# A change to a kernel

A Trainium2 kernel in raw Bass for eight cores. Each change is traced through the code before it is run; then its result is given, and at the end why.

## The inputs

From the reference program:

~~~python
kernel_name = 'mk_dlrm_tower_d1_rec_r8_d5b4e5'
~~~

The reference program's inputs, by name, type and shape, before any split over the cores:

~~~text
dense_ctx: float32 [2048, 16]
ids: int32 [2048, 32]
tbl_0: float32 [1000, 32]
tbl_1: float32 [1000, 32]
tbl_2: float32 [1000, 32]
tbl_3: float32 [125000, 32]
tbl_4: float32 [1000, 32]
tbl_5: float32 [125000, 32]
tbl_6: float32 [1000, 32]
tbl_7: float32 [12500, 32]
tbl_8: float32 [1000, 32]
tbl_9: float32 [125000, 32]
tbl_10: float32 [12500, 32]
tbl_11: float32 [12500, 32]
tbl_12: float32 [125000, 32]
tbl_13: float32 [1000, 32]
tbl_14: float32 [12500, 32]
tbl_15: float32 [125000, 32]
tbl_16: float32 [125000, 32]
tbl_17: float32 [12500, 32]
tbl_18: float32 [1250, 32]
tbl_19: float32 [125000, 32]
tbl_20: float32 [1250, 32]
tbl_21: float32 [12500, 32]
tbl_22: float32 [12500, 32]
tbl_23: float32 [1000, 32]
tbl_24: float32 [1250, 32]
tbl_25: float32 [1250, 32]
tbl_26: float32 [1000, 32]
tbl_27: float32 [1250, 32]
tbl_28: float32 [1000, 32]
tbl_29: float32 [1000, 32]
tbl_30: float32 [1250, 32]
tbl_31: float32 [1000, 32]
W_top1: float32 [145, 512]
b_top1: float32 [512]
W_top2: float32 [512, 256]
b_top2: float32 [256]
W_top3: float32 [256, 1]
L0_rec_W0: float32 [128, 1024]
L0_rec_b0: float32 [128]
L0_rec_W1: float32 [128, 2048]
L0_rec_b1: float32 [128]
L0_rec_W2: float32 [1, 2048]
L0_rec_b2: float32 [1]
~~~

## The kernel

This version passes the check below. Parts that the changes do not touch are left out, as marked.

~~~python
import numpy as np
import concourse.bass as bass
from concourse import mybir
from contextlib import ExitStack
F32 = mybir.dt.float32
F32R = mybir.dt.float32r
I32 = mybir.dt.int32
ALU = mybir.AluOpType
ACT = mybir.ActivationFunctionType
AX = mybir.AxisListType
CORES = 8
B, F, D = 2048 // CORES, 32, 32
O = 128
H = O // 2
DENSE, HID1, HID2 = 16, 512, 256
T = 512
SB = T // D
NQ = B // SB
QUAD = 4
NK = NQ // QUAD
REP = 128 // F
ROT_PAIRS = F // REP // 2
GATHERS = SB * F // 128
SHIFT_S, SHIFT_HALF = 4, F // 2
SHIFT0 = [t % 4 + SHIFT_HALF * (t // 4) for t in range(2 * ROT_PAIRS)]
ROT = 2 * ROT_PAIRS
W0_TILES, W1_TILES, W2_TILES = 4, 16, QUAD
W1_SPLIT = W1_TILES // 2 + 2
AHEAD = 2
ALL_SPLIT_FROM, LATE_HI_STEP, LATE_LO_STEP = 14, 11, 12
OWN_STEP, DENSE_STEP = 3, 14
PICKED = [None, 0, 1, ROT // 2, 2, 3]
PICKS = len(PICKED)
PICKED_CHUNKS = 2
ALONE = QUAD + 2
W = GATHERS * D
LAYER1 = [("L1", u, half, 0) for u in range(ROT_PAIRS) for half in range(2)]
STREAM = LAYER1[0:4] + [("L0", 0, 0, 2)] + LAYER1[4:6] + [("L0", 1, 0, 2)] + LAYER1[6:8]
FIRST_STREAMS = {0: LAYER1[0:4] + [("L0", 0, 0, 1)] + LAYER1[4:6] + [("L0", 1, 0, 1)] + LAYER1[6:8],
                 1: (LAYER1[0:4] + [("L0", 0, 0, 1), ("L0", 1, 0, 1)] + LAYER1[4:6] + [("L0", 0, 0, 2), LAYER1[6],
                     ("L0", 1, 0, 2), LAYER1[7]])}
def forms_of(entry):
    kind, u, half, _ = entry
    return "split" if kind == "L1" and half == 1 and u >= 1 else "whole"
P_RING, PART_RING = 8, 4
X_RING, XG_RING, XQ_RING, XREP_RING, DIRECT_RING = 3, 4, 3, 2, 3
LOW_BACK, FIRST_LOW_BACK, FIRST_STEPS = 2, 1, 3
AT_Z0, AT_Z1 = 3, 6
AT_H1LO = {q: 9 if q + AHEAD < NQ else 7 for q in range(1, NQ)}
AT_V = {q: 9 if q + AHEAD < NQ else 7 for q in range(1, NQ - 1)}
LAST_Z2_BY_ACT, LAST_Z2_BY_DVE = (0, 1), (2, 3)
AT_X_MAIN = {(0, 7): 1, (1, 6): 2, (1, 11): 3, **{(q, 9): q + AHEAD for q in range(2, NQ - AHEAD)}}
FIRST_Z0, FIRST_Z1 = {0: 8, 1: 7}, {1: 2}
AT_SPREAD = (0, 8)
Z2_PRODUCT, Z2_SUM, Z2_OUT = (1, 3), (1, 5), (1, 6)
W1_PARTS, W2_PARTS = (0, 1), (0, 7)
TOP_LOAD_STEP = 2
XS_AT = {0: [3], 1: [4], 3: [8], 4: [9], 5: [10, 11], 6: [12], 7: [13], 8: [14], 9: [15]}
XS_LATE = {1: [5], 2: [6], 3: [7]}
XQ_AT = {1: [0, 1, 2, 3], 2: [4, 5], 3: [6], 4: [7], 5: [8, 9], 6: [10, 11], 7: [12], 8: [13], 9: [14], 10: [15]}
def gather_after(q, g):
    if q < QUAD:
        return None if q < 3 else 5 + g
    n = (q - QUAD) * GATHERS + g
    return 12 + 5 * n // 4 if q < 2 * QUAD else 24 + 2 * (n - QUAD * GATHERS)
TO_HID1, TO_HID2 = [(14, 1), (14, 2), (14, 3), (14, 4)], (15, 3)
HID1_OUT, HID2_OUT = {(14, 5): (0, 1), (14, 7): (2, 3)}, (15, 6)
MLP_BLOCKS = [(0, B // 2), (B // 2, B)]
class Slot:
    def __init__(self, entry, step, at):
        self.kind, self.u, self.half, ahead = entry
        self.step, self.at = step, at
        self.late = step >= ALL_SPLIT_FROM and self.u >= 1 and self.half == 0
        self.split = self.late or forms_of(entry) == "split"
        self.q = step + ahead
def all_slots():
    slots = [Slot(e, -1, u) for u, e in enumerate([("L0", 0, 0, 1), ("L0", 1, 0, 1)])]
    for q in range(NQ):
        stream = FIRST_STREAMS.get(q, STREAM if q + AHEAD < NQ else LAYER1)
        slots += [Slot(e, q, at) for at, e in enumerate(stream)]
    part = 0
    for n, x in enumerate(slots):
        x.n = n + 1
        part += x.split
        x.part = part
    return slots
SLOTS = all_slots()
STEPS = {q: [x for x in SLOTS if x.step == q] for q in range(-1, NQ)}
PARTS = [x for x in SLOTS if x.split]
FIRST_L1 = next(x.n for x in SLOTS if x.kind == "L1")
def slot_of(kind, q, u, half=0):
    return next(x for x in SLOTS if (x.kind, x.q, x.u, x.half) == (kind, q, u, half))
def last_of(kind, q):
    return [x for x in SLOTS if (x.kind, x.q) == (kind, q)][-1]
def windows(xs, q, first, rows):
    return bass.AP(tensor=xs.tensor, offset=xs.offset + (2 * F * q + first) * T,
                   ap=[[T, F], [SHIFT_S * T, REP], [1, rows * T]])
def scratch_rows(xs, q, n):
    return bass.AP(tensor=xs.tensor, offset=xs.offset + 2 * F * q * T + GATHERS * D * n,
                   ap=[[T, F], [F * T, 2], [1, GATHERS * D]])
def px_unit(q):
    return q if q < ALONE else ALONE - 1 + q // QUAD
def last_chunk(unit):
    return unit if unit < ALONE else QUAD * (unit - ALONE + 2) - 1
PX_AT = {(0, 4): 1, (1, 4): 2, (1, 10): 3, (2, 8): 4, (3, 8): 5,
         **{(max(QUAD * k, ALONE) - AHEAD, 8): ALONE - 1 + k for k in range(1, NK)}}
def build(nc, table, ids, dense_ctx, w0_d, w0x_d, w1_d, w2_d, bias_d, ones_d, pick_d, spread_d,
          W_top1, wtd_d, b_top1, W_top2, b_top2, W_top3, out):
    ctx = ExitStack()
    with ctx:
        def sb(name, shape, dt=F32):
            return ctx.enter_context(nc.sbuf_tensor(name, shape, dt))
        def ps(name, shape):
            return ctx.enter_context(nc.psum_tensor(name, shape, F32))
        def sem(name):
            return ctx.enter_context(nc.semaphore(name))
        xs = nc.dram_tensor("x_scratch", (NQ, 2 * F, T), F32).ap()
        ids_t = sb("ids_t", [128, NQ * GATHERS + 1], I32)
        idx, base = ids_t[:, 0:NQ * GATHERS], ids_t[:, NQ * GATHERS:NQ * GATHERS + 1]
        XG = sb("XG", [128, XG_RING, GATHERS * D])
        XQ, XQrot = sb("XQ", [128, XQ_RING, T]), sb("XQrot", [128, T])
        xrep = sb("xrep", [128, XREP_RING, T])
        xrot = sb("xrot", [128, X_RING, ROT, T])
        hT_rows = sb("hT_rows", [128, T])
        hT = hT_rows[0:H, :]
        hrep = sb("hrep", [128, 2, 2, T])
        P = sb("P", [128, P_RING, 2, T])
        Phi, Plo = sb("Phi", [128, PART_RING, 2, T], F32R), sb("Plo", [128, PART_RING, 2, T], F32R)
        PX = sb("PX", [128, T])
        PXhi, PXlo = sb("PXhi", [128, 2, T], F32R), sb("PXlo", [128, 2, T], F32R)
        direct = sb("direct", [128, DIRECT_RING, T])
        h1f_rows, h1 = sb("h1f_rows", [128, T]), sb("h1", [128, T], F32R)
        h1f = h1f_rows[0:H, :]
        Qp = sb("Qp", [128, T])
        ones = sb("ones", [128, QUAD])
        z2m = sb("z2m", [128, NK, QUAD, SB // REP, REP])
        feat = sb("feat", [128, B])
        W0xhi, W0xmix = sb("W0xhi", [128, 4, 128], F32R), sb("W0xmix", [128, 128], F32R)
        own_hi, own_mix = sb("own_hi", [128, QUAD, 128], F32R), sb("own_mix", [128, QUAD, 128], F32R)
        W0f, W1f = sb("W0f", [128, W0_TILES, 128]), sb("W1f", [128, W1_TILES, 128])
        split_tiles = W1_TILES - W1_SPLIT
        W1hi, W1lo = sb("W1hi", [128, split_tiles, 128], F32R), sb("W1lo", [128, split_tiles, 128], F32R)
        W2hi, W2lo = sb("W2hi", [128, W2_TILES, 128], F32R), sb("W2lo", [128, W2_TILES, 128], F32R)
        bias = sb("bias", [128, 3])
        b0t, b1t, b2t = (bias[:, n:n + 1] for n in range(3))
        W2f = sb("W2f", [H, 128])
        late_hi, late_lo = sb("late_hi", [128, 6, 128], F32R), sb("late_lo", [128, 6, 128], F32R)
        late_w = W1f[:, 2:8, :]
        wt1, wtz = sb("wt1", [128, HID1]), sb("wtz", [128, HID1])
        wtd, denseT = W0f[:, :, :].rearrange("p t n -> p (t n)"), PX[:, 0:B]
        w0x_sum = wt1[:, :].rearrange("p (t n) -> p t n", n=128)
        w0x_low = wtz[:, 0:2 * 128].rearrange("p (t n) -> p t n", n=128)
        wt2, wt3 = sb("wt2", [128, HID1 // 128, HID2]), sb("wt3", [128, HID2 // 128, 1])
        w0x_flat = wt2[:, :, :].rearrange("p k n -> p (k n)")
        w0x = w0x_flat.rearrange("p (t f n) -> p t f n", t=2, n=128)
        bt1, bt2 = sb("bt1", [128, HID1 // 128]), sb("bt2", [128, HID2 // 128])
        hid1, hid2 = sb("hid1", [128, HID1 // 128, B]), sb("hid2", [128, HID2 // 128, B])
# ... lines 158 to 166 left out
        def pz1(n):
            return banks[:, 3 * (n % 2), :]
        spread_banks = pV, pM
        def by_blocks(a):
            return a.rearrange("p (n c) -> p n c", n=REP)
        def picked_at(chunk, k):
            first = 3 if chunk else QUAD * (k // QUAD)
            return banks[:, first:first + REP, W * (k % QUAD):W * (k % QUAD) + W]
        def piece(chunk, k, n):
            return picked_at(chunk, k)[:, n, :]
        picked_pair = banks[:, 0:REP, W:3 * W].rearrange("p n (t c) -> p t n c", c=W)
        def copy_of(chunk, k):
            return by_blocks(xrep[:, chunk, :] if k == 0 else xrot[:, chunk, PICKED[k], :])
# ... lines 180 to 182 left out
        top_loaded, w1f_loaded = sem("top_loaded"), sem("w1f_loaded")
# ... lines 184 to 186 left out
        h_spread = sem("h_spread")
        w0_sum, w_hi, w_low_rows, w_lo, z2m_zero = (sem("w0_sum"), sem("w_hi"), sem("w_low_rows"), sem("w_lo"),
                                                    sem("z2m_zero"))
        xg_gathered = [sem(f"xg_gathered{r}") for r in range(XG_RING)]
# ... lines 191 to 193 left out
        xrep_loaded = [sem(f"xrep_loaded{r}") for r in range(XREP_RING)]
        early_loaded = [sem(f"early_loaded{r}") for r in range(X_RING)]
        across_loaded, middle_loaded = {2: sem("across_loaded2")}, sem("middle_loaded")
        late_loaded = [sem(f"late_loaded{r}") for r in range(X_RING)]
        h_made = sem("h_made")
        h_loaded = [sem(f"h_loaded{r}") for r in range(2)]
        made = sem("made")
        hi_ready, lo_ready, main_done = sem("hi_ready"), sem("lo_ready"), sem("main_done")
        px_made, pxhi_ready, pxlo_ready = sem("px_made"), sem("pxhi_ready"), sem("pxlo_ready")
        z0_done, z0_read, z1_read = sem("z0_done"), sem("z0_read"), sem("z1_read")
        h1_ready, h1lo_ready, direct_used = sem("h1_ready"), sem("h1lo_ready"), sem("direct_used")
        v_done, q_done, ones_loaded = sem("v_done"), sem("q_done"), sem("ones_loaded")
        z2_sum, z2_ready = sem("z2_sum"), sem("z2_ready")
        hid1_done, hid1_act = sem("hid1_done"), sem("hid1_act")
        hid2_done, hid2_act = sem("hid2_done"), sem("hid2_act")
        y_done, y_copied, stored = sem("y_done"), sem("y_copied"), sem("stored")
        own_made, dense_loaded = sem("own_made"), sem("dense_loaded")
        late_hi_made, late_lo_made = sem("late_hi_made"), sem("late_lo_made")
        hid2_by_dve, y_first_copied = sem("hid2_by_dve"), sem("y_first_copied")
        TOP_LOADS = 6
        def gathered(q):
            return xg_gathered[q % XG_RING], 16 * GATHERS * (q // XG_RING + 1)
        def written(q):
            return xs_written[q % XG_RING], 16 * REP * (q // XG_RING + 1)
        def write_scratch(engine, q, parts):
            engine.wait_ge(*gathered(q))
            for n in parts:
                engine.dma_start(scratch_rows(xs, q, n), XG[F * n:F * n + F, q % XG_RING, :].unsqueeze(1)
                                 .broadcast_to([F, 2, GATHERS * D])).then_inc(xs_written[q % XG_RING], 16)
        def turn(q, ring):
            return 16 * (q // ring + 1)
        def turn_past_picked(q, ring):
            return 16 * len(range(q, PICKED_CHUNKS - 1, -ring))
        def z2_of(rows, k):
            return pV[rows, k % 2, 0:SB // REP * QUAD].rearrange("p (n c) -> p c n", c=QUAD)
        def hid1_psum(blk, m):
            first, end = MLP_BLOCKS[blk]
            n = end - first
            if blk == 0:
                return pM[:, m // 2, n * (m % 2):n * (m % 2) + n]
            return pM[:, m, 0:n] if m < 2 else pz0[:, m % 2, 0:n]
        def hid2_psum(blk, m):
            first, end = MLP_BLOCKS[blk]
            return (pz1(m) if blk else pM[:, m, :])[:, 0:end - first]
        def y_psum(blk):
            first, end = MLP_BLOCKS[blk]
            return (pM if blk else pV)[0:1, blk, 0:end - first]
        block = ctx.enter_context(nc.Block())
        @block.sync
        def _(sp):
            def load_xrep(q):
                if q >= XREP_RING:
                    sp.wait_ge(made, last_of("L0", q - XREP_RING).n)
                    if q - XREP_RING < ALONE:
                        sp.wait_ge(px_made, q - XREP_RING + 1)
                sp.wait_ge(*written(q))
                sp.dma_start(xrep[:, q % XREP_RING, :], xs[q, 0:F, :].unsqueeze(1).broadcast_to([F, REP, T])
                             ).then_inc(xrep_loaded[q % XREP_RING], 16)
            def load_early(q):
                if q >= X_RING:
                    sp.wait_ge(made, slot_of("L1", q - X_RING, 1, 1).n)
                sp.wait_ge(*written(q))
                sp.dma_start(xrot[:, q % X_RING, 0:ROT // 2, :].rearrange("p r t -> p (r t)"),
                             windows(xs, q, SHIFT0[0], ROT // 2)).then_inc(early_loaded[q % X_RING], 16)
            def load_middle(q):
                sp.wait_ge(*written(q))
                sp.dma_start(xrot[:, q % X_RING, 2:ROT // 2, :].rearrange("p r t -> p (r t)"),
                             windows(xs, q, SHIFT0[2], ROT // 2 - 2)).then_inc(middle_loaded, 16)
            def load_across(q):
                sp.wait_ge(*written(q))
                sp.dma_start(xrot[:, q % X_RING, ROT // 2, :], windows(xs, q, SHIFT0[ROT // 2], 1)).then_inc(across_loaded[q], 16)
            def load_late(q):
                if q >= X_RING:
                    sp.wait_ge(made, last_of("L1", q - X_RING).n)
                    if q - X_RING < ALONE:
                        sp.wait_ge(px_made, q - X_RING + 1)
                sp.wait_ge(*written(q))
                first = ROT // 2 + (q < X_RING)
                sp.dma_start(xrot[:, q % X_RING, first:ROT, :].rearrange("p r t -> p (r t)"),
                             windows(xs, q, SHIFT0[first], ROT - first)).then_inc(late_loaded[q % X_RING], 16)
            def load_xq(q):
                k, c = divmod(q, QUAD)
                rows = slice(F * c, F * c + F)
                if k >= XQ_RING:
                    sp.wait_ge(q_done, k - XQ_RING + 1)
                sp.wait_ge(*written(q))
                sp.dma_start(XQ[rows, k % XQ_RING, :], xs[q, 0:F, :]).then_inc(xq_loaded[k % XQ_RING], 16)
                if k >= 1:
                    if k >= 2:
                        sp.wait_ge(px_made, ALONE + k - 1)
                    sp.dma_start(XQrot[rows, :], xs[q, F // 2:F // 2 + F, :]).then_inc(xqrot_loaded, 16)
            def load_top(n):
                to, of = [(wt1[:, :], W_top1[0:128, :]),
                          (wtz[:, :], W_top1[128:129, :].broadcast_to([128, HID1])),
                          (wt2[:, :, :], W_top2.rearrange("(k p) n -> p k n", p=128)),
                          (wt3[:, :, :], W_top3.rearrange("(k p) n -> p k n", p=128)),
                          (bt1[:, :], b_top1.rearrange("(m p) -> p m", p=128)),
                          (bt2[:, :], b_top2.rearrange("(m p) -> p m", p=128))][n]
                sp.dma_start(to, of, allow_slow_non_contiguous=True).then_inc(top_loaded, 16)
            sp.dma_start(ids_t[:, :], ids).then_inc(idx_loaded, 16)
            sp.wait_ge(idx_loaded, 16)
            sp.dma_start(pick_flat, pick_d).then_inc(pick_loaded, 16)
            write_scratch(sp, 0, range(REP))
            sp.dma_start(W1f[:, :, :], w1_d).then_inc(w1f_loaded, 16)
            load_late(0)
            write_scratch(sp, 1, range(REP))
            load_middle(1)
            load_late(1)
            write_scratch(sp, 2, range(REP))
            load_xrep(2)
            load_early(2)
            load_across(2)
            for q in range(NQ):
                if q == DENSE_STEP:
                    sp.wait_ge(main_done, last_of("L0", NQ - 1).n)
                    sp.dma_start(wtd, wtd_d).then_inc(dense_loaded, 16)
                    sp.wait_ge(pxlo_ready, px_unit(NQ - 1) + 1)
# ... lines 311 to 313 left out
                for c in XQ_AT.get(q, []):
                    load_xq(c)
                if q + X_RING < NQ:
                    load_early(q + X_RING)
                    load_xrep(q + X_RING)
                if q == 0:
                    load_late(2)
                for c in XS_LATE.get(q, []):
                    write_scratch(sp, c, range(REP))
                if q + X_RING < NQ:
                    load_late(q + X_RING)
                if 0 <= q - TOP_LOAD_STEP < TOP_LOADS:
                    load_top(q - TOP_LOAD_STEP)
            sp.wait_ge(y_first_copied, 1)
            sp.wait_ge(y_copied, 1)
# ... lines 329 to 331 left out
        def _(pool):
            def gather(q, g):
                if q == PICKED_CHUNKS and g == 0:
                    pool.wait_ge(h_spread, 2)
                if q >= XG_RING and g == 0:
                    pool.wait_ge(*written(q - XG_RING))
                after = gather_after(q, g)
                if after is not None:
                    pool.wait_ge(made, after)
                n = q * GATHERS + g
                nc.gpsimd.indirect_dma_start(XG[:, q % XG_RING, D * g:D * g + D], None, table,
                                             bass.IndirectOffsetOnAxis(ap=idx[:, n:n + 1], axis=0)
                                             ).then_inc(xg_gathered[q % XG_RING], 16)
            pool.wait_ge(idx_ready, 1)
            for q in range(NQ):
                for g in range(GATHERS):
                    gather(q, g)
        @block.vector
        def _(dve):
            def product(x):
                ring = x.n - 1
                if ring >= P_RING:
                    before = SLOTS[ring - P_RING]
                    if before.split:
                        dve.wait_ge(lo_ready, before.part)
                    else:
                        dve.wait_ge(main_done, before.n)
                pair = xrot[:, x.q % X_RING, 2 * x.u:2 * x.u + 2, :]
                if 2 * x.u >= ROT // 2:
                    dve.wait_ge(late_loaded[x.q % X_RING], turn(x.q, X_RING))
                    if x.q in across_loaded:
                        dve.wait_ge(across_loaded[x.q], 16)
                if x.q < PICKED_CHUNKS:
                    if x.q == 0:
                        dve.wait_ge(copied, PICKS if x.kind == "L1" else (1, 3)[x.u])
                    else:
                        dve.wait_ge(copied, PICKS + (3 if (x.kind, x.u) == ("L0", 0) else QUAD))
                        if x.u == 1:
                            dve.wait_ge(middle_loaded, 16)
                elif 2 * x.u < ROT // 2:
                    dve.wait_ge(early_loaded[x.q % X_RING], turn_past_picked(x.q, X_RING))
                if x.kind == "L1" and x.q < len(spread_banks):
                    dve.wait_ge(h_spread, 2 * x.q + x.half + 1)
                    other = spread_banks[x.q][:, x.half, :]
                elif x.kind == "L1":
                    dve.wait_ge(h_loaded[x.q % 2], 32 * (x.q // 2))
                    other = hrep[:, x.q % 2, x.half, :]
                else:
                    other = xrep[:, x.q % XREP_RING, :]
                    if x.q == 0:
                        if x.u == 0:
                            pair = picked_pair
                            other = by_blocks(other).unsqueeze(1).broadcast_to([128, 2, REP, W])
                            nc.vector.tensor_tensor(P[:, ring % P_RING, :, :].rearrange("p t (n c) -> p t n c", n=REP),
                                                    pair, other, ALU.mult).then_inc(made, 1)
                            return
                    elif x.q >= PICKED_CHUNKS:
                        dve.wait_ge(xrep_loaded[x.q % XREP_RING], turn_past_picked(x.q, XREP_RING))
                nc.vector.tensor_tensor(P[:, ring % P_RING, :, :], pair,
                                        other.unsqueeze(1).broadcast_to([128, 2, T]), ALU.mult).then_inc(made, 1)
            def low_part(x):
                if not x.split:
                    return
                dve.wait_ge(hi_ready, x.part)
                whole = P[:, (x.n - 1) % P_RING, :, :]
                r = (x.part - 1) % PART_RING
                nc.vector.tensor_tensor(Plo[:, r, :, :], whole, Phi[:, r, :, :].bitcast(F32),
                                        ALU.subtract).then_inc(lo_ready, 1)
            def px_product(unit):
                if unit >= 1:
                    dve.wait_ge(pxlo_ready, unit)
                if unit < ALONE:
                    if unit == 0:
                        dve.wait_ge(copied, 1)
                        nc.vector.tensor_tensor(by_blocks(PX[:, :]), by_blocks(xrep[:, 0, :]), picked_at(0, QUAD - 1),
                                                ALU.mult).then_inc(px_made, 1)
                        return
                    if unit < PICKED_CHUNKS:
                        dve.wait_ge(copied, PICKS * unit + QUAD)
                    else:
                        if unit in across_loaded:
                            dve.wait_ge(across_loaded[unit], 16)
                        else:
                            dve.wait_ge(late_loaded[unit % X_RING], turn(unit, X_RING))
                        dve.wait_ge(xrep_loaded[unit % XREP_RING], turn_past_picked(unit, XREP_RING))
                    one = xrep[:, unit % XREP_RING, :]
                    other = xrot[:, unit % X_RING, ROT // 2, :]
                else:
                    k = unit - ALONE + 1
                    dve.wait_ge(xqrot_loaded, 16 * QUAD * k)
                    dve.wait_ge(xq_loaded[k % XQ_RING], QUAD * turn(k, XQ_RING))
                    one, other = XQ[:, k % XQ_RING, :], XQrot[:, :]
                nc.vector.tensor_tensor(PX[:, :], one, other, ALU.mult).then_inc(px_made, 1)
            def px_low(unit):
                dve.wait_ge(pxhi_ready, unit + 1)
                nc.vector.tensor_tensor(PXlo[:, unit % 2, :], PX[:, :], PXhi[:, unit % 2, :].bitcast(F32),
                                        ALU.subtract).then_inc(pxlo_ready, 1)
            def h1_low(q):
                dve.wait_ge(h1_ready, q + 1)
                nc.vector.tensor_tensor(h1[H:128, :], h1f, h1[0:H, :].bitcast(F32),
                                        ALU.subtract).then_inc(h1lo_ready, 1)
            def direct_sum(q):
                dve.wait_ge(z0_read, q + 1)
                dve.wait_ge(z1_read, q + 1)
                if q == 0:
                    dve.wait_ge(h_spread, 2 * len(spread_banks))
                nc.vector.tensor_reduce(feat[:, SB * q:SB * q + SB],
                                        direct[:, q % DIRECT_RING, :].rearrange("p (b d) -> p b d", d=D),
                                        AX.X, ALU.add).then_inc(direct_used, 1)
            def z2_product(k):
                if k >= 1:
                    dve.wait_ge(z2_sum, k)
                dve.wait_ge(v_done, QUAD * (k + 1))
                dve.wait_ge(xq_loaded[k % XQ_RING], QUAD * turn(k, XQ_RING))
                nc.vector.tensor_tensor(Qp[:, :], pV[:, k % 2, :], XQ[:, k % XQ_RING, :], ALU.mult).then_inc(q_done, 1)
            dve.wait_ge(idx_loaded, 16)
            nc.vector.tensor_tensor(idx, idx, base.broadcast_to([128, NQ * GATHERS]), ALU.add).then_inc(idx_ready, 1)
            dve.wait_ge(w0_loaded, 16)
            nc.vector.tensor_tensor(W0f[:, :, :], w0a, w0b, ALU.add).then_inc(w0_sum, 1)
            dve.wait_ge(w0x_loaded, 16)
            nc.vector.tensor_tensor(w0x_sum[:, :, :], w0x[:, 0, :, :], w0x[:, 1, :, :], ALU.add).then_inc(w0_sum, 1)
            nc.vector.memset(z2m[:, :, :, :, :], 0.0).then_inc(z2m_zero, 1)
            dve.wait_ge(w_hi, 1)
            nc.vector.tensor_tensor(w0x_low[:, :, :], w0x_sum[:, 0:2, :], W0xhi[:, 0:2, :].bitcast(F32),
                                    ALU.subtract).then_inc(w_low_rows, 1)
            dve.wait_ge(w_low_rows, 1)
            nc.vector.tensor_tensor(W0xmix[:, :], w0x_low[:, 0, :], W0xhi[:, 2, :].bitcast(F32), ALU.add).then_inc(w_lo, 1)
            nc.vector.tensor_tensor(w0x_low[:, 1, :], w0x_low[:, 1, :], W0xhi[:, 3, :].bitcast(F32),
                                    ALU.add).then_inc(w_low_rows, 1)
            product(STEPS[-1][0])
            px_product(0)
            product(STEPS[-1][1])
            px_low(0)
            def w1_low():
                dve.wait_ge(w_hi, 2)
                dve.wait_ge(w1f_loaded, 16)
                nc.vector.tensor_tensor(W1lo[:, :, :], W1f[:, W1_SPLIT:W1_TILES, :], W1hi[:, :, :].bitcast(F32),
                                        ALU.subtract).then_inc(w_lo, 1)
            def w2_low():
                dve.wait_ge(w_hi, 3)
                dve.wait_ge(w2_loaded, 16)
                nc.vector.tensor_tensor(W2lo[:, :, :], w2, W2hi[:, :, :].bitcast(F32), ALU.subtract).then_inc(w_lo, 1)
            order = [x for q in range(NQ) for x in STEPS[q]]
            low_behind = {order.index(x) + (FIRST_LOW_BACK if x.step < FIRST_STEPS else LOW_BACK): x
                          for x in order if x.split}
            for q in range(NQ):
                if q == OWN_STEP:
                    dve.wait_ge(ones_loaded, 16)
                    dve.wait_ge(w_low_rows, 2)
                    for to, of in ((own_mix, w0x_low[:, 1, :]), (own_hi, W0xhi[:, 1, :].bitcast(F32))):
                        nc.vector.tensor_tensor(to[:, :, :], of.unsqueeze(1).broadcast_to([128, QUAD, 128]),
                                                ones[:, :].unsqueeze(2).broadcast_to([128, QUAD, 128]),
                                                ALU.mult).then_inc(own_made, 1)
                if q == LATE_LO_STEP:
                    dve.wait_ge(late_hi_made, 1)
                    nc.vector.tensor_tensor(late_lo[:, :, :], late_w, late_hi[:, :, :].bitcast(F32),
                                            ALU.subtract).then_inc(late_lo_made, 1)
                for x in STEPS[q]:
                    product(x)
                    if order.index(x) in low_behind:
                        low_part(low_behind[order.index(x)])
                    if (q, x.at) == W1_PARTS:
                        w1_low()
                    if (q, x.at) == W2_PARTS:
                        w2_low()
                    if (q, x.at) in PX_AT:
                        px_product(PX_AT[q, x.at])
                    if (q, x.at - 1) in PX_AT:
                        px_low(PX_AT[q, x.at - 1])
                    if q >= 1 and x.at == AT_H1LO[q]:
                        h1_low(q - 1)
                    if q >= 1 and x.at == AT_H1LO[q]:
                        direct_sum(q - 1)
                    if q >= QUAD and (q % QUAD, x.at) == Z2_PRODUCT:
                        z2_product(q // QUAD - 1)
            for n in range(len(order), len(order) + LOW_BACK):
                if n in low_behind:
                    low_part(low_behind[n])
            dve.wait_ge(main_done, last_of("L1", NQ - 1).n)
            nc.vector.tensor_scalar(direct[H:128, (NQ - 1) % DIRECT_RING, :], pz1(NQ - 1)[H:128, :], b1t[H:128, :], 0.0,
                                    ALU.add, ALU.max).then_inc(z1_read, 1)
            direct_sum(NQ - 1)
            z2_product(NK - 1)
            dve.wait_ge(z2_sum, NK)
            for b in LAST_Z2_BY_DVE:
                rows = slice(D * b, D * b + D)
                nc.vector.tensor_scalar(z2m[rows, NK - 1, :, :, b], z2_of(rows, NK - 1), b2t[rows, :], 0.0,
                                        ALU.add, ALU.max).then_inc(z2_ready, 1)
            first, end = MLP_BLOCKS[1]
            dve.wait_ge(y_done, 1)
            nc.vector.tensor_copy(y[:, 0:first], y_psum(0)).then_inc(y_first_copied, 1)
            dve.wait_ge(hid2_done, 4)
            nc.vector.tensor_scalar(hid2[:, 1, first:end], hid2_psum(1, 1), bt2[:, 1:2], 0.0,
                                    ALU.add, ALU.max).then_inc(hid2_by_dve, 1)
        @block.scalar
        def _(act):
            def high_part(x):
                if not x.split:
                    return
                if x.part > PART_RING:
                    act.wait_ge(main_done, PARTS[x.part - 1 - PART_RING].n)
                act.wait_ge(made, x.n)
                whole = P[:, (x.n - 1) % P_RING, :, :]
                nc.scalar.copy(Phi[:, (x.part - 1) % PART_RING, :, :], whole).then_inc(hi_ready, 1)
            def px_high(unit):
                act.wait_ge(px_made, unit + 1)
                if unit >= 2:
                    act.wait_ge(z0_done, last_chunk(unit - 2) + 1)
                nc.scalar.copy(PXhi[:, unit % 2, :], PX[:, :]).then_inc(pxhi_ready, 1)
            def z0_out(q):
                act.wait_ge(z0_done, q + 1)
                if 1 <= q <= len(spread_banks):
                    act.wait_ge(h_spread, 2 * q)
                elif q >= 1:
                    act.wait_ge(h_loaded[(q - 1) % 2], 32 * ((q - 1) // 2))
                nc.scalar.activation(hT, pz0[0:H, q % 2, :], ACT.Relu,
                                     bias=b0t[0:H, :]).then_inc(h_made, 1)
                if q >= DIRECT_RING:
                    act.wait_ge(direct_used, q - DIRECT_RING + 1)
                nc.scalar.activation(direct[0:H, q % DIRECT_RING, :], pz0[H:128, q % 2, :], ACT.Relu,
                                     bias=b0t[H:128, :]).then_inc(z0_read, 1)
            def spread_h(q):
                act.wait_ge(h_made, q + 1)
                if q >= 4:
                    act.wait_ge(made, last_of("L1", q - 2).n)
                for half in range(2):
                    act.dma_start(hrep[:, q % 2, half, :], hT[F * half:F * half + F, :].unsqueeze(1)
                                  .broadcast_to([F, REP, T])).then_inc(h_loaded[q % 2], 16)
            def z1_out(q):
                act.wait_ge(main_done, last_of("L1", q).n)
                z = pz1(q)
                if q + 1 == NQ:
# ... lines 564 to 572 left out
            def z2_out(k, parts=range(REP)):
                act.wait_ge(z2_sum, k + 1)
                if k == 0:
                    act.wait_ge(z2m_zero, 1)
                for b in parts:
                    rows = slice(D * b, D * b + D)
                    nc.scalar.activation(z2m[rows, k, :, :, b], z2_of(rows, k), ACT.Relu,
                                         bias=b2t[rows, :]).then_inc(z2_ready, 1)
# ... lines 581 to 585 left out
            act.wait_ge(w0_sum, 2)
            nc.scalar.copy(W0xhi[:, :, :], w0x_sum[:, :, :]).then_inc(w_hi, 1)
            def copy_picked(chunk, k):
                nc.scalar.copy(copy_of(chunk, k), picked_at(chunk, k)).then_inc(copied, 1)
# ... lines 590 to 602 left out
            act.dma_start(W2f[:, :], w2_d[0:H, W2_TILES - 1, :]).then_inc(w2f_loaded, 16)
            act.dma_start(ones[:, :], ones_d).then_inc(ones_loaded, 16)
            act.wait_ge(pick_done, 3)
            for k in range(QUAD):
                copy_picked(1, k)
            def w2_high():
                act.wait_ge(w2_loaded, 16)
                nc.scalar.copy(W2hi[:, :, :], w2).then_inc(w_hi, 1)
            def hid1_out(blk, parts=range(HID1 // 128)):
                first, end = MLP_BLOCKS[blk]
                for m in parts:
                    act.wait_ge(hid1_done, 4 * blk + (2 * (m // 2) + 2 if blk == 0 else m + 1))
                    nc.scalar.activation(hid1[:, m, first:end], hid1_psum(blk, m), ACT.Relu,
                                         bias=bt1[:, m:m + 1]).then_inc(hid1_act, 1)
            def hid2_out(blk):
                first, end = MLP_BLOCKS[blk]
                for m in (range(HID2 // 128) if blk == 0 else [0]):
                    act.wait_ge(hid2_done, 2 * blk + m + 1)
                    nc.scalar.activation(hid2[:, m, first:end], hid2_psum(blk, m), ACT.Relu,
                                         bias=bt2[:, m:m + 1]).then_inc(hid2_act, 1)
            def last_y_out():
                first, end = MLP_BLOCKS[1]
                act.wait_ge(y_done, 2)
                nc.scalar.copy(y[:, first:end], y_psum(1)).then_inc(y_copied, 1)
            for q in range(NQ):
# ... lines 628 to 630 left out
                for x in STEPS[q]:
                    high_part(x)
                    if (q, x.at) == W2_PARTS:
                        w2_high()
                    if (q, x.at) in PX_AT:
                        px_high(PX_AT[q, x.at])
                    if q < NQ - 1 and x.at == FIRST_Z0.get(q, AT_Z0):
                        z0_out(q + 1)
                        if q + 1 >= len(spread_banks):
                            spread_h(q + 1)
                    if q >= 1 and x.at == FIRST_Z1.get(q, AT_Z1):
                        z1_out(q - 1)
                    if q >= QUAD and (q % QUAD, x.at) == Z2_OUT:
                        z2_out(q // QUAD - 1)
                    if (q, x.at) in HID1_OUT:
                        act.wait_ge(top_loaded, 16 * TOP_LOADS)
                        hid1_out(0, HID1_OUT[q, x.at])
                    if (q, x.at) == HID2_OUT:
                        hid2_out(0)
            z1_out(NQ - 1)
# ... lines 651 to 655 left out
        def _(pe):
            def main(x):
                if x.kind == "L0":
                    acc, full_w = pz0[:, x.q % 2, :], W0f[:, 2 * x.u:2 * x.u + 2, :]
                    opens, closes = x.u == 0, False
                    if opens and x.q >= 2:
                        pe.wait_ge(z0_read, x.q - 1)
                    elif opens:
                        pe.wait_ge(copied, 3)
                else:
                    first = W1_TILES // 2 * x.half + 2 * x.u
                    acc, full_w = pz1(x.q), W1f[:, first:first + 2, :]
                    split = slice(first - W1_SPLIT, first - W1_SPLIT + 2)
                    opens, closes = (x.u, x.half) == (0, 0), x is last_of("L1", x.q)
                    if opens and x.q >= 2:
                        pe.wait_ge(z1_read, x.q - 1)
                    elif opens:
# ... lines 673 to 675 left out
                if x.split:
# ... lines 677 to 685 left out
                    for t in range(2):
                        nc.tensor.matmul(acc, lo_w[:, t, :], Phi[:, r, t, :], start=opens and t == 0, stop=False)
                        nc.tensor.matmul(acc, hi_w[:, t, :], Phi[:, r, t, :], start=False, stop=False)
                    pe.wait_ge(lo_ready, x.part)
                    for t in range(2):
                        last = nc.tensor.matmul(acc, hi_w[:, t, :], Plo[:, r, t, :], start=False,
                                                stop=closes and t == 1)
                else:
                    pe.wait_ge(made, x.n)
                    for t in range(2):
                        last = nc.tensor.matmul(acc, full_w[:, t, :], P[:, (x.n - 1) % P_RING, t, :],
                                                start=opens and t == 0, stop=closes and t == 1)
                last.then_inc(main_done, 1)
            def x_main(q):
                pe.wait_ge(pxlo_ready, px_unit(q) + 1)
                acc, r = pz0[:, q % 2, :], px_unit(q) % 2
                mix_w, hi_w = W0xmix[:, :], W0xhi[:, 0, :]
                if q >= ALONE:
                    if q == ALONE:
                        pe.wait_ge(own_made, 2)
                    mix_w, hi_w = own_mix[:, q % QUAD, :], own_hi[:, q % QUAD, :]
                nc.tensor.matmul(acc, mix_w, PXhi[:, r, :], start=False, stop=False)
                nc.tensor.matmul(acc, hi_w, PXlo[:, r, :], start=False, stop=True).then_inc(z0_done, 1)
            def layer2(q):
# ... lines 710 to 715 left out
                pe.wait_ge(h1lo_ready, q + 1)
                if c == 0 and k >= 2:
                    pe.wait_ge(z2_ready, REP * (k - 1))
                nc.tensor.matmul(pV[:, k % 2, :], W2lo[:, c, :], h1[:, :], start=c == 0, stop=False)
                nc.tensor.matmul(pV[:, k % 2, :], W2hi[:, c, :], h1[:, :], start=False,
                                 stop=c == QUAD - 1).then_inc(v_done, 1)
            def layer2_sum(k):
                if k == 0:
                    pe.wait_ge(ones_loaded, 16)
                pe.wait_ge(q_done, k + 1)
                for n in range(SB // REP):
                    last = nc.tensor.matmul(pV[:, k % 2, QUAD * n:QUAD * n + QUAD], Qp[:, 128 * n:128 * n + 128],
                                            ones[:, :], start=True, stop=True)
                last.then_inc(z2_sum, 1)
            def to_hid1(blk, part=0):
# ... lines 731 to 733 left out
                def dense(m):
                    nc.tensor.matmul(hid1_psum(blk, m), wtd[:, 128 * m:128 * m + 128], denseT[:, first:end],
                                     start=True, stop=False)
                def features(m):
                    nc.tensor.matmul(hid1_psum(blk, m), wt1[:, 128 * m:128 * m + 128], feat[:, first:end],
                                     start=False, stop=False)
                def layer2_sums(m):
                    nc.tensor.matmul(hid1_psum(blk, m), wtz[:, 128 * m:128 * m + 128], z2,
                                     start=False, stop=True).then_inc(hid1_done, 1)
# ... lines 743 to 769 left out
            def to_hid2(blk):
                first, end = MLP_BLOCKS[blk]
                if blk == 1:
                    pe.wait_ge(z1_read, NQ)
                for k in range(HID1 // 128):
                    pe.wait_ge(hid1_act, 4 if blk == 0 else 4 + k + 1)
                    for m in range(HID2 // 128):
                        last = nc.tensor.matmul(hid2_psum(blk, m), wt2[:, k, 128 * m:128 * m + 128],
                                                hid1[:, k, first:end], start=k == 0, stop=k == 3)
                        if k == 3:
                            last.then_inc(hid2_done, 1)
            def to_y(blk):
                first, end = MLP_BLOCKS[blk]
                if blk == 0:
                    pe.wait_ge(hid2_act, 2)
                    pe.wait_ge(z2_ready, REP * (NK - 1))
                for k in range(HID2 // 128):
                    if blk == 1:
                        pe.wait_ge(*((hid2_act, 3), (hid2_by_dve, 1))[k])
                    last = nc.tensor.matmul(y_psum(blk), wt3[:, k, :], hid2[:, k, first:end],
                                            start=k == 0, stop=k == 1)
                last.then_inc(y_done, 1)
            pe.wait_ge(pick_loaded, 16)
            pe.wait_ge(*gathered(0))
            def pick(chunk, ks):
                for k in ks:
                    for n in range(REP):
                        rows = slice(F * n, F * n + F)
                        last = nc.tensor.matmul(piece(chunk, k, n), pick_w[rows, k, :], XG[rows, chunk, :],
                                                start=True, stop=True)
                last.then_inc(pick_done, 1)
# ... lines 801 to 809 left out
            def spread_rows(q):
                pe.wait_ge(h_made, q + 1)
                for half in range(2):
                    nc.tensor.matmul(spread_banks[q][:, half, :], spread[:, half, :], hT,
                                     start=True, stop=True).then_inc(h_spread, 1)
# ... lines 815 to 818 left out
            for q in range(NQ):
                for x in STEPS[q]:
                    main(x)
                    if (q, x.at) in AT_X_MAIN:
                        x_main(AT_X_MAIN[q, x.at])
                    if (q, x.at) == AT_SPREAD:
                        spread_rows(1)
                    if x.at == AT_V.get(q):
                        if q == 1:
                            pe.wait_ge(w_lo, 3)
                        layer2(q - 1)
                    if q >= QUAD and (q % QUAD, x.at) == Z2_SUM:
                        layer2_sum(q // QUAD - 1)
                    if (q, x.at) in TO_HID1:
                        to_hid1(0, TO_HID1.index((q, x.at)))
                    if (q, x.at) == TO_HID2:
                        to_hid2(0)
            to_hid1(1)
            to_hid2(1)
            to_y(1)
def rotations():
    i, s = np.divmod(np.arange(128), REP)
    return (i[:, None] + np.array(SHIFT0)[None, :] + SHIFT_S * s[:, None]) % F
def laid_out(inputs):
# ... lines 843 to 859 left out
    for k in range(PICKS):
        of = np.arange(128) // REP if k == 0 else m[:, PICKED[k]]
        for n in range(REP):
            pick[F * n + of, k, np.arange(128)] = 1
    spread = np.zeros((H, 2, 128), np.float32)
    for half in range(2):
# ... lines 866 to 871 left out
    shared = {"table": np.concatenate(tables), "w1": w1, "w2": w2,
              "w0": np.concatenate([w0a, w0b], axis=1).reshape(128, -1), "w0x": w0x.transpose(2, 0, 1, 3).reshape(128, -1),
              "pick": pick.reshape(128, -1), "spread": spread.reshape(H, -1), "ones": np.kron(np.eye(QUAD, dtype=np.float32), np.ones((F, 1), np.float32)),
              "bias": np.stack([np.broadcast_to(np.asarray(inputs["L0_rec_b" + n]), 128) for n in "012"], axis=1)}
    for name in ("W_top1", "b_top1", "W_top2", "b_top2", "W_top3"):
        shared[name] = np.asarray(inputs[name])
# ... lines 878 to 881 left out
    base = np.broadcast_to(np.tile(first_row, REP).astype(ids.dtype)[:, None], (CORES, 128, 1))
# ... lines 883 to 887 left out
def kernel(**inputs):
# ... lines 889 to 892 left out
    d = {name: nc.dram_tensor("in_" + name, a.shape, mybir.dt.from_np(a.dtype), kind="ExternalInput").ap()
         for name, a in {**shared, **own[0]}.items()}
    out = nc.dram_tensor("y_out", (B, 1), F32, kind="ExternalOutput").ap()
    build(nc, d["table"], d["ids"], d["dense"], d["w0"], d["w0x"], d["w1"], d["w2"], d["bias"], d["ones"], d["pick"], d["spread"],
          d["W_top1"], d["wtd"], d["b_top1"], d["W_top2"], d["b_top2"], d["W_top3"], out)
    maps = [{"in_" + name: a for name, a in {**shared, **mine}.items()} for mine in own]
# ... lines 899 to 901 left out
~~~

## The check

Each version is built for the chip and then run in the instruction-level simulator with its race detector on. The run must end, and the outputs must be finite and agree with the reference within bounds. A version can fail by a data race, a semaphore race, a deadlock, NaN or inf, wrong values, a read of memory that it has not written, or a refusal by the build. The simulator fills memory that was never written with NaN and refuses most reads of bytes that still belong to an earlier tile.

## Change 1, to the kernel above

~~~diff
--- before.py
+++ after.py
@@ -28,7 +28,7 @@
 W1_SPLIT = W1_TILES // 2 + 2
 AHEAD = 2
 ALL_SPLIT_FROM, LATE_HI_STEP, LATE_LO_STEP = 14, 11, 12
-OWN_STEP, DENSE_STEP = 3, 14
+OWN_AT, DENSE_STEP = (4, 2), 14
 PICKED = [None, 0, 1, ROT // 2, 2, 3]
 PICKS = len(PICKED)
 PICKED_CHUNKS = 2
@@ -37,8 +37,8 @@
 LAYER1 = [("L1", u, half, 0) for u in range(ROT_PAIRS) for half in range(2)]
 STREAM = LAYER1[0:4] + [("L0", 0, 0, 2)] + LAYER1[4:6] + [("L0", 1, 0, 2)] + LAYER1[6:8]
 FIRST_STREAMS = {0: LAYER1[0:4] + [("L0", 0, 0, 1)] + LAYER1[4:6] + [("L0", 1, 0, 1)] + LAYER1[6:8],
-                 1: (LAYER1[0:4] + [("L0", 0, 0, 1), ("L0", 1, 0, 1)] + LAYER1[4:6] + [("L0", 0, 0, 2), LAYER1[6],
-                     ("L0", 1, 0, 2), LAYER1[7]])}
+                 1: [LAYER1[0], ("L0", 0, 0, 1), ("L0", 1, 0, 1), LAYER1[3], LAYER1[1], LAYER1[2], LAYER1[4], LAYER1[5],
+                     ("L0", 0, 0, 2), LAYER1[6], ("L0", 1, 0, 2), LAYER1[7]]}
 def forms_of(entry):
     kind, u, half, _ = entry
     return "split" if kind == "L1" and half == 1 and u >= 1 else "whole"
@@ -49,8 +49,8 @@
 AT_H1LO = {q: 9 if q + AHEAD < NQ else 7 for q in range(1, NQ)}
 AT_V = {q: 9 if q + AHEAD < NQ else 7 for q in range(1, NQ - 1)}
 LAST_Z2_BY_ACT, LAST_Z2_BY_DVE = (0, 1), (2, 3)
-AT_X_MAIN = {(0, 7): 1, (1, 6): 2, (1, 11): 3, **{(q, 9): q + AHEAD for q in range(2, NQ - AHEAD)}}
-FIRST_Z0, FIRST_Z1 = {0: 8, 1: 7}, {1: 2}
+AT_X_MAIN = {(0, 7): 1, (1, 2): 2, (1, 11): 3, **{(q, 9): q + AHEAD for q in range(2, NQ - AHEAD)}}
+FIRST_Z0, FIRST_Z1 = {0: 8, 1: 4}, {1: 2}
 AT_SPREAD = (0, 8)
 Z2_PRODUCT, Z2_SUM, Z2_OUT = (1, 3), (1, 5), (1, 6)
 W1_PARTS, W2_PARTS = (0, 1), (0, 7)
@@ -90,6 +90,8 @@
 FIRST_L1 = next(x.n for x in SLOTS if x.kind == "L1")
 def slot_of(kind, q, u, half=0):
     return next(x for x in SLOTS if (x.kind, x.q, x.u, x.half) == (kind, q, u, half))
+def last_early(q):
+    return max(x.n for x in SLOTS if (x.kind, x.q) == ("L1", q) and 2 * x.u < ROT // 2)
 def last_of(kind, q):
     return [x for x in SLOTS if (x.kind, x.q) == (kind, q)][-1]
 def windows(xs, q, first, rows):
@@ -102,7 +104,7 @@
     return q if q < ALONE else ALONE - 1 + q // QUAD
 def last_chunk(unit):
     return unit if unit < ALONE else QUAD * (unit - ALONE + 2) - 1
-PX_AT = {(0, 4): 1, (1, 4): 2, (1, 10): 3, (2, 8): 4, (3, 8): 5,
+PX_AT = {(0, 4): 1, (1, 2): 2, (1, 10): 3, (2, 8): 4, (3, 8): 5,
          **{(max(QUAD * k, ALONE) - AHEAD, 8): ALONE - 1 + k for k in range(1, NK)}}
 def build(nc, table, ids, dense_ctx, w0_d, w0x_d, w1_d, w2_d, bias_d, ones_d, pick_d, spread_d,
           W_top1, wtd_d, b_top1, W_top2, b_top2, W_top3, out):
@@ -251,7 +253,7 @@
                              ).then_inc(xrep_loaded[q % XREP_RING], 16)
             def load_early(q):
                 if q >= X_RING:
-                    sp.wait_ge(made, slot_of("L1", q - X_RING, 1, 1).n)
+                    sp.wait_ge(made, last_early(q - X_RING))
                 sp.wait_ge(*written(q))
                 sp.dma_start(xrot[:, q % X_RING, 0:ROT // 2, :].rearrange("p r t -> p (r t)"),
                              windows(xs, q, SHIFT0[0], ROT // 2)).then_inc(early_loaded[q % X_RING], 16)
@@ -462,6 +464,13 @@
             px_product(0)
             product(STEPS[-1][1])
             px_low(0)
+            def own_tiles():
+                dve.wait_ge(ones_loaded, 16)
+                dve.wait_ge(w_low_rows, 2)
+                for to, of in ((own_mix, w0x_low[:, 1, :]), (own_hi, W0xhi[:, 1, :].bitcast(F32))):
+                    nc.vector.tensor_tensor(to[:, :, :], of.unsqueeze(1).broadcast_to([128, QUAD, 128]),
+                                            ones[:, :].unsqueeze(2).broadcast_to([128, QUAD, 128]),
+                                            ALU.mult).then_inc(own_made, 1)
             def w1_low():
                 dve.wait_ge(w_hi, 2)
                 dve.wait_ge(w1f_loaded, 16)
@@ -475,13 +484,6 @@
             low_behind = {order.index(x) + (FIRST_LOW_BACK if x.step < FIRST_STEPS else LOW_BACK): x
                           for x in order if x.split}
             for q in range(NQ):
-                if q == OWN_STEP:
-                    dve.wait_ge(ones_loaded, 16)
-                    dve.wait_ge(w_low_rows, 2)
-                    for to, of in ((own_mix, w0x_low[:, 1, :]), (own_hi, W0xhi[:, 1, :].bitcast(F32))):
-                        nc.vector.tensor_tensor(to[:, :, :], of.unsqueeze(1).broadcast_to([128, QUAD, 128]),
-                                                ones[:, :].unsqueeze(2).broadcast_to([128, QUAD, 128]),
-                                                ALU.mult).then_inc(own_made, 1)
                 if q == LATE_LO_STEP:
                     dve.wait_ge(late_hi_made, 1)
                     nc.vector.tensor_tensor(late_lo[:, :, :], late_w, late_hi[:, :, :].bitcast(F32),
@@ -490,6 +492,8 @@
                     product(x)
                     if order.index(x) in low_behind:
                         low_part(low_behind[order.index(x)])
+                    if (q, x.at) == OWN_AT:
+                        own_tiles()
                     if (q, x.at) == W1_PARTS:
                         w1_low()
                     if (q, x.at) == W2_PARTS:
~~~

### Trace

1. The hunks, in the diff's order.
- `OWN_STEP` becomes `OWN_AT = (4, 2)`: the place on the Vector queue where `own_mix` and `own_hi` are built.
- `FIRST_STREAMS[1]` is reordered: slot numbers 13 to 24, rings `P`, `Phi`, `Plo`, accumulators `pz0` and `pz1`.
- `AT_X_MAIN` moves chunk 2 from (1, 6) to (1, 2), and `FIRST_Z0[1]` goes from 7 to 4: `z0_done`, `hT`, `direct`, `hrep`.
- `last_early` is new, and `load_early` waits on it: `xrot` rows 0 to 3, `made`.
- `PX_AT` moves unit 2 from (1, 4) to (1, 2): `PX`, `PXhi`, `PXlo`.
- `own_tiles` becomes a function; the block at the top of step 3 goes, and the call comes after `product(x)` at (4, 2): reads `w0x_low`, `W0xhi`, `ones`; semaphores `ones_loaded`, `w_low_rows`, `own_made`.

2. Numbers first. NQ = 16, ROT = 8, GATHERS = 4. Step -1 holds n = 1, 2; step 0 holds n = 3 to 12; step 1 holds n = 13 to 24; step 2 holds 25 to 34; step 3 holds 35 to 44; step 4 holds 45 to 54. The new step 1 is 13 L1(0,0), 14 L0(0) of chunk 2, 15 L0(1) of chunk 2, 16 L1(1,1), 17 L1(0,1), 18 L1(1,0), 19 L1(2,0), 20 L1(2,1), 21 L0(0) of chunk 3, 22 L1(3,0), 23 L0(1) of chunk 3, 24 L1(3,1). All eight L1 entries occur once. The opener (0,0) is first and the closer, `last_of("L1", 1)`, is 24, so the group on `pz1(1)` still opens and closes properly.

3. Do the rings hold with the new order? Split slots are 6, 9, 12 (parts 1 to 3), then 16, 20, 24 (parts 4 to 6). Product 14 reuses the slot of 6 and waits `lo_ready` 1; that low part follows product 7. Product 17 waits `lo_ready` 2, product 20 waits `lo_ready` 3 (issued behind 13), and product 24 waits `lo_ready` 4 (issued behind 17). Part 5 in `Phi` waits `main_done` of slot 6. Each wait points to earlier work on the queues, which settles the rings.

4. Is data for slots 14 and 15 present that early? `product` waits `early_loaded[2]` at 16 and `xrep_loaded[0]` at 16. The sync queue issues both loads before its loop, and they depend on gather 2, which waits `h_spread` 2 from work before step 1. On the PE side, slot 14 opens `pz0[:, 0, :]` after `z0_read` 1. The wait is satisfied by the first `z0_out`.

5. Can the moved PX unit 2 lock up? The Vector queue does 13, 14, 15, then `px_product(2)` with `pxlo_ready` 2 (unit 1 was lowered at (0, 5)) and `across_loaded[2]`. The Scalar queue at (1, 2) runs `px_high(2)` (`px_made` 3, `z0_done` 1), then `z1_out(0)`, whose printed wait is `main_done` 12. The Vector queue then runs product 16 (needs `h_spread` 4 from `spread_rows(1)` at (0, 8)) and `px_low(2)`. `x_main(2)` after PE slot 15 waits `pxlo_ready` 3. None of these needs `z1_out(0)` first, so the waits form no circle.

6. `z0_out(2)` at Scalar (1, 4) waits `z0_done` 3, given by `x_main(2)` before PE slot 16. It overwrites `hT` after `h_spread` 4, so both matmuls of `spread_rows(1)` have completed. It then fills `direct` slot 2 for the first time, and `spread_h(2)` fills `hrep[:, 0]`. Part of `z1_out` and of `layer2` is left out, but neither is altered.

7. `load_early(4)` overwrites `xrot[:, 1, 0:4]`. The old bound would be slot 16, while slots 17 and 18 still read those rows. `last_early(1)` is max over 13, 16, 17, 18, which is 18. For chunk 0 it is 6, and for the regular streams it is the (1,1) slot, as before. Gathers 4 and 5 wait `made` 12 to 15 and 17 to 20, all reachable without `load_early(4)`. This hunk is consistent.

8. Now the own tiles. Consumer side: `if q == ALONE: pe.wait_ge(own_made, 2)` with ALONE = 6, in `x_main(6)` at PE (4, 9). The call at Vector (4, 2) precedes product 54 and all that (4, 9) needs, so the consumer is late enough.

9. Source side: which bytes does `own_tiles` read? `w0x_low = wtz[:, 0:2 * 128]...`, and `w0x_low[:, 1, :]` is `wtz[:, 128:256]`. Who else writes `wtz`? `load_top(1)` does: `(wtz[:, :], W_top1[128:129, :].broadcast_to([128, HID1]))`, all 512 columns. It is called when `q - TOP_LOAD_STEP` is 1, so in sync iteration q = 3. `load_top` has no wait of its own.

10. How far must the Vector queue be when sync reaches that DMA? In iteration 3: `load_early(6)` waits the (1,1) slot of step 3; `load_xrep(6)` waits L0 of chunk 4 (step 2) and `px_made` 5 (issued at (3, 8)); `write_scratch(7)` and, from the `XS_AT` table, chunk 8 lean on gathers held to at most `made` 30. `load_late(6)` waits `made` of `last_of("L1", 3)`, which is 44, and `px_made` 4. The strongest bound is 44, the end of step 3. Lines 311 to 313 of this loop are left out and the diff does not touch them.

11. Before the change, the reads of `w0x_low` stood ahead of product 35 on the Vector queue, so `made` 44 came after them. Now `own_tiles` stands after product 47. The condition `made >= 44` is met while products 45, 46 and 47 and the `own_mix` instruction are still to run. The DMA is therefore free to write `wtz[:, 128:256]` before, during or after the read. In `own_tiles`, `ones_loaded` and `w_low_rows` 2 cover only the producers; nothing there refers to `top_loaded`, and nothing on sync waits `own_made`.

12. Could timing hide it? The Trainium skill's DMA page puts a transfer's fixed cost near 2 µs, and three fp32 two-input products of 1024 elements take over 3 µs on VectorE's 1x rate. The load would probably land first and `own_mix` would carry rows of `W_top1`, spoiling chunks 6 and on. Either way the two accesses are unordered. `own_hi` reads `W0xhi`, a buffer of its own, and is not affected.

13. Weighing: the reordered step 1 holds together by its waits. The moved `own_tiles` reads `wtz` bytes that a sync-queue DMA overwrites with no ordering between them, on every schedule. Wrong values would be the later symptom; the race detector should report first. The forecast is a data race on `wtz` between `load_top(1)` and the `own_mix` product.

Verdict before the run: it fails with a data race (chance of passing: 4 in 100).

### Result

The version failed with a data race.

~~~text
RaceCondition: Single-core race (core 0)
READ(wtz) without proper synchronization with prior op WRITE(wtz) that updates top_loaded to 32, but this READ only waited on top_loaded >= 0. The prior op is SDMA packets on HWDGE queue of SP (qSPDynamicHW) engines 0,1,2,3,4,5,6,7,8,9,10,11,12,13,14,15 (#69 on engine 0).
Prior Instruction I-179 :  SP DMACopy out=[dt.float32@wtz_set:[[512, 128], [1, 512]]] in=[dt.float32@in_W_top1_set+65536:[[0, 128], [1, 512]]] queue=qSPDynamicHW mode=Copy oob_is_err=True cce_op=AluOpType.bypass single_packet=False ant_dge_precooked=True  update:S[top_loaded]+=16
Current Instruction I-896 : DVE TensorTensor wait:S[w_low_rows]>=2 out=[dt.float32r@own_mix_set:[[512, 128], [1, 512]]] in=[dt.float32@wtz_set+128:[[512, 128], [0, 4], [1, 128]], dt.float32@ones_set:[[4, 128], [1, 4], [0, 128]]] op=AluOpType.mult  update:S[own_made]++1
~~~

## Trying a fix

Steps 9 to 11 found this fault: `I-179` is `load_top(1)` writing all 512 columns of `wtz`, and `I-896` is the `own_mix` product reading `wtz` from column 128. Sync is held only to `made` 44, so `load_top(1)` has to wait for `own_made`.

~~~diff
--- before.py
+++ after.py
@@ -292,4 +292,6 @@
                           (bt1[:, :], b_top1.rearrange("(m p) -> p m", p=128)),
                           (bt2[:, :], b_top2.rearrange("(m p) -> p m", p=128))][n]
+                if n == 1:
+                    sp.wait_ge(own_made, 2)
                 sp.dma_start(to, of, allow_slow_non_contiguous=True).then_inc(top_loaded, 16)
             sp.dma_start(ids_t[:, :], ids).then_inc(idx_loaded, 16)
~~~

`own_made` 2 comes after both products of `own_tiles`, so the load can no longer pass the read of `wtz`. The new risk is a deadlock: sync now stops at the end of iteration 3 until the Vector queue passes product 47. That product needs `xrot` rows of chunk 4 from iteration 1, and the PX loads for unit 5 come from iteration 2, so no circle is seen. A later fault could still be hidden, but that seems unlikely. Chance of passing: 92 in 100.

The patched version passed the check.

The pass bears out that ordering `load_top(1)` after `own_made` removes the race; it was run in the simulator, not on a chip. It cures the fault and keeps the whole change. Count 1, from `own_mix`, would do; 2 also waits for `own_hi`. Later sync loads now queue behind that wait. `TOP_LOAD_STEP = 3`, not run, would put `load_top(1)` behind `load_late(7)` and its `made` 54.

## Why change 1 failed

The deciding rule is the Trainium skill's, in its architecture overview and DMA pages: engines and DMAs are ordered only through semaphores. Before the change no wait on sync named this read; the block at `q == OWN_STEP` stood ahead of product 35 on VectorE's FIFO queue, so the wait for `made` 44 covered it. A chip could be harmed: an early load would put `W_top1` values into `own_mix`, used from chunk 6 on.

The trace in hindsight. The forecast was right. Step 11 decided it, on step 9's bytes and step 10's bound of 44.

Step 10 has one false figure: "`px_made` 5 (issued at (3, 8))". The fifth `px_made` comes from unit 4, and `PX_AT` gives `(2, 8): 4`; (3, 8) holds unit 5, which gives 6. The bound of 44 stands.

Step 4 rests on unprinted calls: `spread_rows(0)` and the first `z0_out`. Step 11's remark that nothing on sync waits `own_made` cannot cover the left-out sync lines. Step 12's "rows of `W_top1`" is inexact: `load_top(1)` broadcasts the single row 128 to all partitions, and `own_mix` would take its columns 128 to 255. The step's "would probably land first" was a guess about a chip; the message does name the write as the prior op in the simulator.

The patched version keeps the reordered step 1, so the doubts of steps 3 to 7 are settled for the check. The trace named no second fault.

To carry over. When a read is moved later on its engine, find every buffer that shares its bytes under another name. Recount whether the semaphore value guarding the next overwrite is still reached only after the moved read.
